# A change to a kernel

A Trainium2 kernel in raw Bass. Each change is traced through the code before it is run; then its result is given, and at the end why.

## The inputs

From the reference program:

~~~python
kernel_name = 'mk_perceiver_d1_seqx_r4_e1e522'
~~~

The reference program's inputs, by name, type and shape:

~~~text
x: float32 [64, 64, 256]
ctx_768: float32 [64, 256, 192]
L0_xattn_Wv: float32 [128, 256]
L0_xattn_bv: float32 [128]
L0_xattn_Wt: float32 [128, 192]
L0_xattn_bt: float32 [128]
L0_attn_wq: float32 [256, 256]
L0_attn_bq: float32 [256]
L0_attn_wk: float32 [256, 256]
L0_attn_bk: float32 [256]
L0_attn_wv: float32 [256, 256]
L0_attn_bv: float32 [256]
L0_attn_wo: float32 [256, 256]
L0_attn_bo: float32 [256]
L0_ffn_router_w: float32 [256, 14]
L0_ffn_w1: float32 [14, 256, 512]
L0_ffn_b1: float32 [14, 512]
L0_ffn_w2: float32 [14, 512, 256]
L0_ffn_b2: float32 [14, 256]
~~~

## The kernel

This version passes the check below. Parts that the changes do not touch are left out, as marked.

~~~python
from contextlib import ExitStack
import numpy as np
import concourse.bass as bass
from concourse import mybir
F32 = mybir.dt.float32
BF16 = mybir.dt.bfloat16
U32 = mybir.dt.uint32
I32 = mybir.dt.int32
ALU = mybir.AluOpType
ACT = mybir.ActivationFunctionType
AX = mybir.AxisListType
P = 128
B, S, D = 64, 64, 256
SC, DC, H = 256, 192, 128
NH, HD = 16, 16
E, F = 14, 512
NTOK = B * S
NT = NTOK // P
CB = DC - P
NB = NT // 2
CW = 4 * SC + 2 * SC
KC = D // P
FC = F // P
# ... lines 24 to 26 left out
HG = RG // HD
VW = 2 * (HD + 1)
W2N = 16
W2C = E * FC * D // W2N
NSLOT = NTOK // P + E - 1
# ... lines 32 to 37 left out
LN_EPS, ATT_EPS, COS_EPS = 1e-5, 1e-8, 1e-8
ZEROED, CONSTS = 8, 12
LO, HI = 8, 28
RING, RLO, RHI = 8, 12, 28
RESTS = 12
TURN = 4
GROUP = 4
DX = D + E
# ... lines 46 to 48 left out
LOG_SCALE = 2.0 ** -10
def need(engine, semaphore, value, most=None):
    if isinstance(value, int):
        if value <= 0:
            return
        if most is not None:
            value = min(value, most)
    engine.wait_ge(semaphore, value)
def run_steps(engine, step, first, last, lo=LO, hi=HI, turn=TURN):
    for i in range(first, lo):
        step(i, i % turn)
    with engine.Fori(0, (hi - lo) // turn) as n:
        for k in range(turn):
            step(n * turn + (lo + k), (lo + k) % turn)
    for i in range(hi, last):
        step(i, i % turn)
def live(t):
    return not isinstance(t, int) or 0 <= t < NT
def paired(t):
    return not isinstance(t, int) or 0 <= t < NB
def run_slots(engine, step, first, last, used_tab, begin=0):
    run_steps(engine, lambda i, k: step(i, k, (0, EVEN)), begin, EVEN + last, HEAD + 1, EVEN - 4)
# ... lines 71 to 73 left out
            step(i, i % 4, (EVEN, NSLOT))
def within(t, part):
    return not isinstance(t, int) or part[0] <= t < part[1]
def arrivals(t, slot, ring, each):
# ... lines 78 to 85 stand in the diff
            return ctx.enter_context(nc.sbuf_tensor(name, shape, dtype))
        def sem(name):
            return ctx.enter_context(nc.semaphore(name))
        w2_s = sb("w2_s", [P, E * FC * D])
        tok = sb("tok", [P, NT * D])
        ring = sb("ring", [P, 4, KC * F])
        w1_s = ring
# ... lines 93 to 103 stand in the diff
        av_s = sb("av_s", [P, KC, DX])
        wo_s = sb("wo_s", [P, KC, DX])
        woN_s = sb("woN_s", [P, KC, D])
        rt_s = sb("rt_s", [P, KC, E])
        boc_s = sb("boc_s", [P, KC])
        bor_s = sb("bor_s", [P, KC, E])
# ... lines 110 to 115 stand in the diff
        bo_s = sb("bo_s", [P, D])
        b1_s = sb("b1_s", [P, E * FC])
        ident = sb("ident", [P, P])
        ones = sb("ones", [P, P])
        ones16 = sb("ones16", [P, P], BF16)
        before16 = sb("before16", [P, P], BF16)
        mhalf = sb("mhalf", [P, 1])
        eps = sb("eps", [P, 1])
# ... lines 124 to 133 left out
        vT, vsq = (arena[:, 4096 + n * 2 * D:4096 + (n + 1) * 2 * D].rearrange("p (s j) -> p s j", s=2) for n in range(2))
        norm, rnorm, cos = (arena[:, 5120 + n * 4 * SC:5120 + (n + 1) * 4 * SC].rearrange("p (s j) -> p s j", s=2)
# ... lines 136 to 144 left out
        yout = arena[:, 3584:4608].rearrange("p (s j) -> p s j", s=4)
        slot_b2 = arena[:, 0:4 * D].rearrange("p (s j) -> p s j", s=4)
        slot_rec = sb("slot_rec", [P, 4, REC])
# ... lines 148 to 154 stand in the diff
        stats = sb("stats", [P, 2, 6])
        mv = sb("mv", [P, 2, 2, 2])
        mean = sb("mean", [P, NT])
# ... lines 158 to 186 left out
        earlier = sb("earlier", [P, E], BF16)
# ... lines 188 to 213 left out
        psum = ctx.enter_context(nc.psum_tensor("psum", [P, 8 * 512], F32))
        def bank(n, width=512):
            return psum[:, n * 512:n * 512 + width]
        fold = bank(1)[:, 400:400 + 4 * E].rearrange("p (n e) -> p n e", e=E)
        def t_bank(p, b):
# ... lines 219 to 224 stand in the diff
        rec_in = [sem(f"rec_in{n}") for n in range(4)]
        w1_in = [sem(f"w1_in{n}") for n in range(4)]
        b2_in = [sem(f"b2_in{n}") for n in range(4)]
        y_out = [sem(f"y_out{n}") for n in range(4)]
# ... lines 229 to 235 stand in the diff
            o_psum rsum_ok on_ok ov_ok dot_ok coef_ok along_ok of_ok oT_psum oT_ok wo_psum x3_ok
            bo_added stats3_raw stats3_ok vareps3_ok rstd3_ok std_ok l1_ok logit_ok
            csum_psum centre_ok bor_ok fold_psum fold_ok
# ... lines 239 to 243 left out
        s = {n: sem(n) for n in names}
        block = ctx.enter_context(nc.Block())
        @block.sync
        def _(sp):
            rest = [(wq_s[:, :, :], wqT), (wk_s[:, :, :], wkT), (av_s[:, :, 0:D], avT), (wo_s[:, :, 0:D], woT),
                    (rt_s[:, :, :], routerT), (bq_s[:, :], bq), (bk_s[:, :], bk), (b1_s[:, :], b1T),
                    (woN_s[:, :, :], woN), (boc_s[:, :], boc),
                    (bv_s[:, :], bv.broadcast_to([P, D])), (bo_s[:, :], bo.broadcast_to([P, D]))]
            def load_x(i, k):
# ... lines 253 to 258 stand in the diff
                        sp.dma_start(to, source).then_inc(s["consts_in"], 16)
# ... lines 260 to 272 stand in the diff
            sp.dma_start(routed.rearrange("(e r) c -> r e c", r=REGION)[0:P],
                         pad_rec[:, :].unsqueeze(1).broadcast_to([P, E + 1, REC])).then_inc(s["pads_out"], 16)
            sp.wait_ge(s["zeroed"], ZEROED)
            def attention_moves(i, k):
                p = k % 2
                if isinstance(i, int) and i == LO - 1:
                    sp.wait_ge(s["cos_sbuf"], NB)
                if live(i):
                    need(sp, s["s_psum"], i - 1)
                if not isinstance(i, int):
                    sp.dma_start(w2_s[:, bass.ds((i - LO) * W2C, W2C)],
                                 w2[bass.ds(i - LO, 1)].rearrange("o p j -> (o p) j")).then_inc(s["w2_in"], 16)
# ... lines 285 to 296 left out
            sp.wait_ge(s["head_ok"], 2)
            sp.wait_ge(s["pads_out"], 16)
            for r in range(RING):
                sp.wait_ge(rec_out[r], arrivals(HEADT - RING + r, r, RING, 16))
            sp.wait_ge(s["s_psum"], NT - 1)
            def load_slot(i, k, part):
                if isinstance(i, int) and i == HEAD:
                    sp.wait_ge(s["plan_ok"], 3)
                    for r in range(RING):
                        sp.wait_ge(rec_out[r], arrivals(NT - RING + r, r, RING, 16))
                e = sp.value_load(expert_tab[0:1, bass.ds(i, 1)], min_val=0, max_val=E - 1)
                at = sp.value_load(base_tab[0:1, bass.ds(i, 1)], min_val=0, max_val=E * REGION)
                def load_record():
                    need(sp, s["g_y"], i - 3)
                    need(sp, s["g_token"], i - 3)
                    sp.dma_start(slot_rec[:, k, :], routed[bass.ds(at, P), :]).then_inc(rec_in[k], 16)
                def load_w1():
                    need(sp, s["g_hT_psum"], i - 3)
                    sp.dma_start(w1_s[:, k, :], w1[bass.ds(e, 1)].rearrange("o p j -> (o p) j")).then_inc(w1_in[k], 16)
# ... lines 316 to 322 left out
                sp.dma_start(slot_b2[:, k, :], b2[bass.ds(e, 1), :].broadcast_to([P, D])).then_inc(b2_in[k], 16)
                if isinstance(i, int) and i == part[1] - 1:
                    for t in range(i - 3, i + 1):
                        sp.wait_ge(y_out[t % 4], arrivals(t, t % 4, 4, 16))
            run_slots(sp, load_slot, 0, 0, used_tab)
        @block.gpsimd
        def _(pool):
            for tile, value in ((ident, 0.0), (mhalf, -0.5), (eps, LN_EPS), (ones, 1.0)):
                pool.memset(tile[:], value).then_inc(s["first_made"], 1)
            pool.wait_ge(s["first_made"], 4)
            pool.affine_select(out=ident[:, :], in_=ident[:, :], compare_op=ALU.not_equal, fill=1.0, base=0,
                               pattern=[[-1, P]], channel_multiplier=1).then_inc(s["first_made"], 1)
# ... lines 335 to 353 left out
                    pool.wait_ge(s["zeroed"], ZEROED)
                    pool.iota(pad_rec[:, R_TOK:R_TOK + 1].bitcast(U32), [[0, 1]], base=NOWHERE, channel_multiplier=0)\
                        .then_inc(s["consts_made"], 1)
# ... lines 357 to 369 stand in the diff
                    need(pool, s["stats_ok"], b + 1)
                    pool.tensor_tensor(vareps[:, pair], mv[:, 1 - p, :, 1], eps[:, :].broadcast_to([P, 2]), ALU.add)\
                        .then_inc(s["vareps_ok"], 1)
                    pool.tensor_copy(mean[:, pair], mv[:, 1 - p, :, 0])
                    need(pool, s["vareps_ok"], b + 1)
                    pool.tensor_tensor(rstd[:, pair], vareps[:, pair], mhalf[:, :].broadcast_to([P, 2]), ALU.pow)\
                        .then_inc(s["rstd_ok"], 1)
                    need(pool, s["rstd_ok"], b + 1)
                    pool.tensor_tensor(std[:, pair], vareps[:, pair], rstd[:, pair], ALU.mult).then_inc(s["std_ok"], 1)
                if paired(j):
                    need(pool, s["cos_sbuf"], j + 1)
                    both = tok[:, bass.ds(j * 2 * D, 2 * D)]
                    pool.tensor_tensor(both, both, cos[:, q, :], ALU.add).then_inc(s["tok_sum"], 1)
                if isinstance(j, int) and -2 <= j < 6:
                    later_consts(j + 2)
            def attention_step(i, k):
# ... lines 386 to 402 left out
                if live(y):
                    need(pool, s["on_ok"], y + 1)
                    pool.tensor_tensor(ov[:, :], o_n[:, :], v_s[:, (k - 3) % 4, :], ALU.mult).then_inc(s["ov_ok"], 1)
# ... lines 406 to 421 left out
                if live(i):
                    need(pool, s["xn_ok"], i + 1)
                    pool.tensor_tensor(rows(i), rows(i), bo_s[:, :], ALU.add).then_inc(s["bo_added"], 1)
                for x in sent:
                    send(x, x % RING if isinstance(x, int) else (k - 9) % RING)
                if live(i):
                    need(pool, s["val_ok"], i + 1)
                    need(pool, s["vvsum_raw"], i)
                    pool.tensor_tensor(vv[:, :], v_s[:, k % 4, :], v_s[:, k % 4, :], ALU.mult).then_inc(s["vv_ok"], 1)
                return send
            run_steps(pool, context_step, -4, NB - 1, 6, 10)
            pool.wait_ge(s["consts_in"], 16 * RESTS)
# ... lines 434 to 439 left out
            def expert_step(i, k, part):
# ... lines 441 to 444 left out
                if within(t, part):
# ... lines 446 to 448 left out
                    pool.tensor_tensor(token_of[:, r, :], slot_rec[:, r, R_TOK:R_TOK + 1].bitcast(U32), zero_u[:, :],
                                       ALU.add).then_inc(s["g_token"], 1)
                if not within(i, part):
                    return
                if isinstance(i, int) and i == HEAD:
                    for n in range(HEAD - 3, HEAD):
                        pool.wait_ge(y_out[n % 4], arrivals(n, n % 4, 4, 16))
# ... lines 456 to 474 left out
        def _(dve):
            dve.wait_ge(s["first_made"], 5)
            def ones_of_values():
                dve.wait_ge(s["zeroed"], ZEROED)
                for q in range(2):
                    for b in range(2):
                        dve.memset(vd[0:S, q, b, :, HD:HD + 1], 1.0).then_inc(s["vd_ones"], 1)
# ... lines 482 to 499 stand in the diff
                    for h in range(2):
# ... lines 501 to 512 stand in the diff
                    for h in range(2):
# ... lines 514 to 544 stand in the diff
                    dve.wait_ge(s["fold_psum"], 1)
                    dve.tensor_copy(wo_s[:, :, D:DX], fold[:, 1:1 + KC, :]).then_inc(s["fold_ok"], 1)
                    dve.tensor_copy(lbias[:, :], fold[:, 3, :]).then_inc(s["fold_ok"], 1)
                    dve.wait_ge(s["fold_ok"], 2)
# ... lines 549 to 556 stand in the diff
                t, u, y, w, z = i + 1, i - 1, i - 3, i - 4, i - 5
                if "tile" not in parts:
                    u = y = w = NT
                r = (k - 4) % RING
# ... lines 561 to 565 left out
                done = slice(k % RING, k % RING + GROUP)
# ... lines 567 to 578 left out
                if live(w):
# ... lines 580 to 583 left out
                    dve.tensor_tensor(rec[:, r, 0:D], bank(6, D), rows(w), ALU.add).then_inc(s["x3_ok"], 1)
# ... lines 585 to 600 left out
                def normalise(t, p):
                    if isinstance(t, int):
                        need(dve, s["std_ok"], t // 2 + 1 if t < RLO else NB)
                    need(dve, s["xT_psum"], t - 1)
                    dve.tensor_scalar(xn[:, p, :], rows(t), mean[:, bass.ds(t, 1)], rstd[:, bass.ds(t, 1)],
                                      ALU.subtract, ALU.mult).then_inc(s["xn_ok"], 1)
# ... lines 607 to 630 left out
                if settle:
                    need(dve, s["ranked_ok"], of_last)
                    dve.tensor_reduce(rank[:, :], ranked[:, :, :], AX.X, ALU.add).then_inc(s["rank_ok"], GROUP)
# ... lines 634 to 637 left out
                if live(y):
                    need(dve, s["dot_ok"], y + 1)
                    need(dve, s["rvv_ok"], y + 1)
                    dve.tensor_tensor(coef[:, :], dot[:, :], rvv[:, (k - 3) % 4, :], ALU.mult).then_inc(s["coef_ok"], 1)
# ... lines 642 to 644 left out
                if settle:
                    need(dve, s["esum_ok"], of_last)
                    dve.tensor_tensor(earlier[:, :], earlier[:, :], esum[:, :], ALU.add).then_inc(s["earlier_ok"], GROUP)
# ... lines 648 to 661 left out
                if live(i):
                    need(dve, s["val_psum"], i + 1)
                    need(dve, s["along_ok"], i - 3)
                    dve.tensor_tensor(v_s[:, k % 4, :], bank(6, D), bv_s[:, :], ALU.add).then_inc(s["val_ok"], 1)
                if "finish" in aside:
                    aside["finish"]()
                if live(y):
                    need(dve, s["along_ok"], y + 1)
                    need(dve, s["oT_psum"], y - 1)
                    dve.tensor_tensor(o_f[:, (k - 3) % 2, :], o_n[:, :], along[:, :], ALU.subtract).then_inc(s["of_ok"], 1)
# ... lines 672 to 797 left out
            def normalise_slot(t, r):
                need(dve, rec_in[r], arrivals(t, r, 4, 16))
                need(dve, s["g_xT_psum"], t - 1)
                dve.tensor_scalar(xg[:, r % 2, :], slot_rec[:, r, 0:D], slot_rec[:, r, R_MEAN:R_MEAN + 1],
                                  slot_rec[:, r, R_RSTD:R_RSTD + 1], ALU.subtract, ALU.mult).then_inc(s["g_xg"], 1)
            def finish_slot(u, r):
# ... lines 804 to 806 left out
                dve.tensor_tensor(ysum[:, p, :], bank(2 + p, D), slot_b2[:, r, :], ALU.add).then_inc(s["g_ysum"], 1)
# ... lines 808 to 810 left out
                dve.scalar_tensor_tensor(yout[:, r, :], ysum[:, p, :], slot_rec[:, r, R_PROB:R_PROB + 1],
                                         slot_rec[:, r, 0:D], ALU.mult, ALU.add).then_inc(s["g_y"], 1)
# ... lines 813 to 852 left out
        @block.scalar
        def _(act):
            act.dma_start(wt_s[:, :, :], wtT).then_inc(s["wt_in"], 16)
# ... lines 856 to 880 stand in the diff
                    need(act, s["t_psum"], t + 1)
# ... lines 882 to 887 stand in the diff
                act.activation(probT[:, p, :], psum[:, 1024:2048], ACT.Copy).then_inc(s["pT_ok"], 1)
            def route_exponents(z):
                need(act, s["lcs_ok"], z + 1)
                need(act, s["lsum_ok"], z - 3)
                act.activation(expl[:, :, :], lcs[:, :, :], ACT.Exp).then_inc(s["expl_ok"], GROUP)
            def copy_output(y, q):
                need(act, s["oT_psum"], y + 1)
                need(act, s["wo_psum"], y - 1)
                act.activation(oT[:, q, :], bank(5, D), ACT.Copy).then_inc(s["oT_ok"], 1)
            def exponentiate(u, q):
                need(act, s["centred"], u + 1)
                act.activation(prob[:, q, :], prob[:, q, :], ACT.Exp, scale=HD ** -0.5).then_inc(s["exp_ok"], 1)
# ... lines 900 to 909 left out
            def attention_step(i, k):
# ... lines 911 to 940 left out
                if live(t):
                    need(act, s["xT_psum"], t + 1)
                    need(act, s["val_psum"], t - 1)
                    act.activation(xnT[:, 1 - p, :], bank(5, D), ACT.Copy).then_inc(s["xT_ok"], 1)
                if live(i):
                    spread_keys((4, 6)).then_inc(s["kd_ok"], 1)
                if live(u):
# ... lines 948 to 954 stand in the diff
            attention_step(0, 0)
            context_step(NB + 1, NB + 1)
            run_steps(act, attention_step, 1, NT, RLO)
            def copy_slot(t, q):
                need(act, s["g_xT_psum"], t + 1)
                need(act, s["g_hT_psum"], t - 1)
                act.activation(xgT[:, q, :], bank(4, D), ACT.Copy).then_inc(s["g_xT"], 1)
            def gelu_slot(i, p, e):
                need(act, s["g_hT_psum"], i + 1)
                need(act, s["g_y_psum"], i - 1)
                for f in range(FC):
                    last = act.activation(hidT[:, p, f * P:(f + 1) * P], bank(p)[:, f * P:(f + 1) * P], ACT.Gelu,
                                          bias=b1_s[:, bass.ds(e * FC + f, 1)])
# ... lines 968 to 1008 left out
            run_slots(act, expert_step, -1, 0, used_tab, LOOSE)
        @block.tensor
        def _(pe):
# ... lines 1012 to 1017 stand in the diff
                mm.then_inc(signal, 1)
            def context_step(i, k):
                t, p, n, u, q = i, k % 2, i + 1, i - 1, (k - 1) % 2
                if paired(t):
# ... lines 1022 to 1024 left out
                    else:
                        need(pe, ctx_in[k], arrivals(t, k, 4, 16))
                    need(pe, s["t_sbuf"], t - 1)
                    pe.matmul(t_bank(p, 0), wt_s[:, 0, :], ctx_in_sb[:, k, 0:2 * SC], start=True, stop=False)
                    if isinstance(i, int) and i == 0:
# ... lines 1030 to 1055 stand in the diff
                if paired(t):
                    for b in range(2):
                        r = slice(b * CB, (b + 1) * CB)
                        mm = pe.matmul(t_bank(p, b), wt_s[r, 1, :], ctx_in_sb[r, k, 4 * SC:CW], start=False, stop=True)
                    mm.then_inc(s["t_psum"], 1)
                if paired(u):
                    need(pe, s["t_sbuf"], u + 1)
                    need(pe, s["cos_sbuf"], u)
                    for b in range(2):
                        h = slice(b * S, (b + 1) * S)
                        pe.matmul(bank(2)[h, :], ones[:, h], tsq[:, q, b * 2 * SC:(b + 1) * 2 * SC], start=True, stop=True)
                    for j in range(2):
                        for b in range(2):
                            h = slice(b * S, (b + 1) * S)
# ... lines 1070 to 1094 stand in the diff
                for n in range(NPAIR):
                    mm = pe.transpose(psum[:, 1024 + n * P:1024 + (n + 1) * P], prob[:, p, n * P:(n + 1) * P],
                                      ident[:, :])
                mm.then_inc(s["pT_psum"], 1)
# ... lines 1099 to 1101 left out
            def rank_group(last):
# ... lines 1103 to 1109 left out
                for back in range(1, GROUP):
                    mm = pe.matmul(rank_ps[:, back:, :], ones16[:, :], onehot[:, 0:GROUP - back, :],
                                   start=False, stop=back == GROUP - 1)
                mm.then_inc(s["rank_psum"], GROUP)
# ... lines 1114 to 1116 left out
            def weigh_values(v, p):
# ... lines 1118 to 1120 left out
                for n in range(NPAIR):
                    for b in range(2):
                        h = slice(b * S, (b + 1) * S)
                        mm = pe.matmul(bank(7)[h, n * VW:(n + 1) * VW], probT[:, p, n * P + b * S:n * P + (b + 1) * S],
                                       vd[:, p, b, n, :], start=True, stop=True)
                mm.then_inc(s["o_psum"], 1)
            def project(y, q):
                need(pe, s["logit_ok"], y)
                need(pe, s["oT_ok"], y + 1)
                for d in range(KC):
                    mm = pe.matmul(bank(6, DX), oT[:, q, d * P:(d + 1) * P], wo_s[:, d, :], start=d == 0,
                                   stop=d == KC - 1)
                mm.then_inc(s["wo_psum"], 1)
            def attention_step(i, k):
                p, t, u, v, y, w = k % 2, i + 1, i - 1, i - 2, i - 3, i - 4
                def scores(c):
                    q = (k - 1) % 2
                    for b in range(2):
                        h = slice(b * S, (b + 1) * S)
                        for g in range(2):
                            r = slice(g * RG, (g + 1) * RG)
                            mm = pe.matmul(bank(g)[h, c * HG * S:(c + 1) * HG * S],
# ... lines 1143 to 1160 left out
                if live(i):
                    need(pe, s["xT_ok"], i + 1)
                    need(pe, s["q_ok"], i)
                    for m, weight in enumerate((wk_s, wq_s)):
                        for c in range(KC):
                            at = (m * KC + c) * P
                            for d in range(KC):
                                mm = pe.matmul(bank(4)[:, at:at + P], weight[:, d, c * P:(c + 1) * P],
                                               xnT[:, p, d * P:(d + 1) * P], start=d == 0, stop=d == KC - 1)
                    mm.then_inc(s["qk_psum"], 1)
# ... lines 1171 to 1173 left out
                if live(i):
                    need(pe, s["l1_ok"], i)
                    need(pe, s["logit_ok"], i - 3)
                    if isinstance(i, int) and i == 0:
                        pe.wait_ge(s["t_sbuf"], NB)
                    for d in range(KC):
                        mm = pe.matmul(bank(6, DX), xnT[:, p, d * P:(d + 1) * P], av_s[:, d, :], start=d == 0,
                                       stop=d == KC - 1)
                    mm.then_inc(s["val_psum"], 1)
# ... lines 1183 to 1208 left out
            pe.wait_ge(s["vnorm_sbuf"], NB)
            attention_step(1, 1)
            pe.wait_ge(s["cos_sbuf"], NB)
# ... lines 1212 to 1214 left out
            def first_layer(i, r):
# ... lines 1216 to 1219 left out
                for f in range(FC):
                    for c in range(KC):
                        mm = pe.matmul(bank(p)[:, f * P:(f + 1) * P], w1_s[:, r, c * F + f * P:c * F + (f + 1) * P],
                                       xgT[:, p, c * P:(c + 1) * P], start=c == 0, stop=c == KC - 1)
                mm.then_inc(s["g_hT_psum"], 1)
# ... lines 1225 to 1228 left out
            def second_layer(u, q, e):
                need(pe, s["g_hT"], u + 1)
                need(pe, s["g_ysum"], u - 1)
                for f in range(FC):
                    mm = pe.matmul(bank(2 + q, D), hidT[:, q, f * P:(f + 1) * P],
                                   w2_s[:, bass.ds(e * (FC * D) + f * D, D)], start=f == 0, stop=f == FC - 1)
                mm.then_inc(s["g_y_psum"], 1)
# ... lines 1236 to 1280 left out
            for n, column in enumerate((slot_e, slot_b)):
                mm = pe.transpose(bank(7)[0:1, n * P:n * P + NSLOT], column[:, :], ident[0:NSLOT, 0:NSLOT])
            mm.then_inc(s["rows_psum"], 1)
# ... lines 1284 to 1299 left out
def columns(a):
    return np.ascontiguousarray(a.reshape(-1, P).T)
def in_order(a):
    n = a.reshape(KC, 2, HG, HD, -1).transpose(1, 0, 2, 3, 4)
    return np.ascontiguousarray(n.reshape(a.shape))
def lay_out(x, ctx_768, L0_xattn_Wv, L0_xattn_bv, L0_xattn_Wt, L0_xattn_bt, L0_attn_wq, L0_attn_bq, L0_attn_wk,
            L0_attn_bk, L0_attn_wv, L0_attn_bv, L0_attn_wo, L0_attn_bo, L0_ffn_router_w, L0_ffn_w1, L0_ffn_b1,
            L0_ffn_w2, L0_ffn_b2):
    w1 = L0_ffn_w1.reshape(E, KC, P, F).transpose(0, 2, 1, 3).reshape(E, P, KC * F)
    w2 = L0_ffn_w2.reshape(E, FC, P, D).transpose(0, 2, 1, 3).reshape(E, P, FC * D)
    ctx = ctx_768.reshape(NB, 2, 2, SC, DC)
# ... lines 1311 to 1316 stand in the diff
        "wtT": np.stack([wt[:P], np.concatenate([wt[P:], wt[P:]])], axis=1),
        "xb": np.concatenate([columns(L0_xattn_bv), columns(L0_xattn_bt)], axis=1),
        "wqT": rows_first(L0_attn_wq.T, KC),
        "wkT": rows_first(L0_attn_wk.T, KC),
        "avT": rows_first(in_order(L0_attn_wv).T, KC),
        "woT": rows_first(in_order(L0_attn_wo.T), KC),
        "bq": columns(L0_attn_bq),
        "bk": columns(L0_attn_bk),
        "bv": in_order(L0_attn_bv).reshape(1, D),
        "bo": np.ascontiguousarray(L0_attn_bo.reshape(1, D)),
        "boc": columns(L0_attn_bo),
# ... lines 1328 to 1344 left out
~~~

## The check

Each version is built for the chip and then run in the instruction-level simulator with its race detector on. The run must end, and the outputs must be finite and agree with the reference within bounds. A version can fail by a data race, a semaphore race, a deadlock, NaN or inf, wrong values, a read of memory that it has not written, or a refusal by the build. The simulator fills memory that was never written with NaN and refuses most reads of bytes that still belong to an earlier tile.

## Change 1, to the kernel above

~~~diff
--- before.py
+++ after.py
@@ -78,8 +78,9 @@
     if isinstance(t, int):
         return each * (t // ring + 1)
     return (t - slot) * (each // ring) + each
-def build(nc, x, ctxT, wvT, wtT, xb, wqT, wkT, avT, woT, bq, bk, bv, bo, boc, woN, routerT, w1, w2, b1T, b2, out):
+def build(nc, x, xT, ctxT, wvT, wtT, xb, wqT, wkT, avT, woT, bq, bk, bv, bo, boc, woN, routerT, w1, w2, b1T, b2, out):
     routed = nc.dram_tensor("routed", ((E + 1) * REGION, REC), F32).ap()
+    deviations = nc.dram_tensor("deviations", (NB, P, 2), F32).ap()
     ctx = ExitStack()
     with ctx:
         def sb(name, shape, dtype=F32):
@@ -93,11 +94,12 @@
         ctx_in_sb = w2_s[:, 0:4 * CW].rearrange("p (s j) -> p s j", s=4)
         tT, tsq = (w2_s[:, 4 * CW + n * 8 * SC:4 * CW + (n + 1) * 8 * SC].rearrange("p (s j) -> p s j", s=2)
                    for n in range(2))
-        pair_xn, pair_xnT = (w2_s[:, 4 * CW + 16 * SC + n * 4 * D:4 * CW + 16 * SC + (n + 1) * 4 * D]
-                             .rearrange("p (s j) -> p s j", s=2) for n in range(2))
+        xT_s = w2_s[:, 4 * CW + 16 * SC:4 * CW + 16 * SC + 8 * D].rearrange("p (s j) -> p s j", s=4)
+        std_b = w2_s[:, 4 * CW + 16 * SC + 8 * D:4 * CW + 16 * SC + 10 * D].rearrange("p (s j) -> p s j", s=2)
         def rows(t):
             return tok[:, bass.ds(t * D, D)]
         wv_s = sb("wv_s", [P, KC, H])
+        wvc_s = sb("wvc_s", [P, KC, H])
         wt_s = sb("wt_s", [P, 2, H])
         wq_s = sb("wq_s", [P, KC, D])
         wk_s = sb("wk_s", [P, KC, D])
@@ -110,6 +112,7 @@
         lbias = sb("lbias", [P, E])
         xb_s = sb("xb_s", [P, 2])
         xbv_s, xbt_s = xb_s[:, 0:1], xb_s[:, 1:2]
+        xbs_s = sb("xbs_s", [P, 1])
         bq_s = sb("bq_s", [P, KC])
         bk_s = sb("bk_s", [P, KC])
         bv_s = sb("bv_s", [P, D])
@@ -148,7 +151,9 @@
         pair_stats = sb("pair_stats", [P, 2, 2, 6])
         pair_mv = sb("pair_mv", [P, 2, 2, 2])
         pair_vareps = sb("pair_vareps", [P, 2, 2])
-        pair_rstd = sb("pair_rstd", [P, 2, 2])
+        pair_rstd = sb("pair_rstd", [P, NT])
+        pair_rvar = sb("pair_rvar", [P, NT])
+        pair_std = sb("pair_std", [P, NT])
         vnorm = sb("vnorm", [P, 2, 2])
         xn = sb("xn", [P, 2, D])
         xnT = sb("xnT", [P, 2, D])
@@ -219,6 +224,8 @@
             return bank(4 + 2 * p + b)
         x_in = [sem(f"x_in{n}") for n in range(4)]
         ctx_in = [sem(f"ctx_in{n}") for n in range(4)]
+        xT_in = [sem(f"xT_in{n}") for n in range(4)]
+        std_in = [sem(f"std_in{n}") for n in range(2)]
         kd_in = [sem(f"kd_in{n}") for n in range(2)]
         swap_in = [sem(f"swap_in{n}") for n in range(2)]
         rec_out = [sem(f"rec_out{n}") for n in range(RING)]
@@ -229,7 +236,7 @@
         names = """
             first_made
             wv_in wt_in xb_in ctx_head_in consts_in zeroed consts_made vd_ones w2_in pads_out
-            a_stats_raw a_stats a_vareps a_rstd a_xn a_xT_psum a_xT t_psum t_sbuf v_psum v_sbuf
+            a_stats_raw a_stats a_vareps a_rstd a_std std_out t_psum t_sbuf v_psum v_sbuf vsq_ok
             vnorm_psum vnorm_sbuf dots_psum norms_kept norms_log norms_inv cos_sbuf tok_sum
             stats_raw stats_ok vareps_ok rstd_ok xn_ok xT_psum xT_ok qk_psum k_ok q_ok
             val_psum val_ok vv_ok vvsum_raw rvv_raw rvv_ok vd_ok kd_ok s_psum smax_ok centred exp_ok pT_psum pT_ok
@@ -253,6 +260,8 @@
                 need(sp, x_in[k], arrivals(i - 4, k, 4, 16))
                 sp.dma_start(tok[:, bass.ds(i * 2 * D, 2 * D)].rearrange("p (j d) -> p j d", j=2),
                              x[bass.ds(i * 2 * P, 2 * P), :].rearrange("(j p) d -> p j d", j=2)).then_inc(x_in[k], 16)
+            def load_xT(i, k):
+                sp.dma_start(xT_s[:, k], xT[bass.ds(i, 1)].rearrange("o p j -> (o p) j")).then_inc(xT_in[k], 16)
             def load_tokens(i, k):
                 if isinstance(i, int) and i == 6:
                     for to, source in rest:
@@ -260,13 +269,17 @@
                 if isinstance(i, int) and i == 0:
                     load_x(0, 0)
                     sp.dma_start(ctx_in_sb[:, 0, 0:2 * SC], ctxT[0, :, 0:2 * SC]).then_inc(s["ctx_head_in"], 16)
+                    load_xT(0, 0)
+                    sp.dma_start(ctx_in_sb[:, 0, 2 * SC:CW], ctxT[0, :, 2 * SC:CW]).then_inc(ctx_in[0], 16)
                     load_x(1, 1)
-                    sp.dma_start(ctx_in_sb[:, 0, 2 * SC:CW], ctxT[0, :, 2 * SC:CW]).then_inc(ctx_in[0], 16)
                 else:
                     need(sp, s["t_psum"], i - 3)
                     sp.dma_start(ctx_in_sb[:, k], ctxT[bass.ds(i, 1)].rearrange("o p j -> (o p) j"))\
                         .then_inc(ctx_in[k], 16)
-                if paired(i + 2):
+                    load_xT(i, k)
+                    if isinstance(i, int) and i < 4:
+                        load_x(i + 1, (k + 1) % 4)
+                if paired(i + 2) and not (isinstance(i, int) and i < 3):
                     load_x(i + 2, (k + 2) % 4)
             run_steps(sp, load_tokens, 0, NB, 8, 12)
             sp.wait_ge(s["consts_made"], CONSTS)
@@ -357,13 +370,18 @@
             def context_step(j, k):
                 n, p, q = j + 4, k % 2, k % 2
                 if paired(n):
+                    pair = bass.ds(n * 2, 2)
                     need(pool, s["a_stats"], n + 1)
-                    pool.tensor_tensor(pair_vareps[:, p], pair_mv[:, p, :, 1], eps[:, :].broadcast_to([P, 2]), ALU.add)\
+                    need(pool, s["a_std"], n - 1)
+                    pool.tensor_scalar(pair_vareps[:, p], pair_mv[:, p, :, 1], LN_EPS, 1.0 / LOG_SCALE, ALU.add, ALU.mult)\
                         .then_inc(s["a_vareps"], 1)
                     need(pool, s["a_vareps"], n + 1)
-                    need(pool, s["a_xn"], n - 1)
-                    pool.tensor_tensor(pair_rstd[:, p], pair_vareps[:, p], mhalf[:, :].broadcast_to([P, 2]), ALU.pow)\
+                    pool.tensor_tensor(pair_rstd[:, pair], pair_vareps[:, p], mhalf[:, :].broadcast_to([P, 2]), ALU.pow)\
                         .then_inc(s["a_rstd"], 1)
+                    need(pool, s["a_rstd"], n + 1)
+                    pool.tensor_tensor(pair_rvar[:, pair], pair_rstd[:, pair], pair_rstd[:, pair], ALU.mult)
+                    pool.tensor_tensor(pair_std[:, pair], pair_vareps[:, p], pair_rstd[:, pair], ALU.mult)\
+                        .then_inc(s["a_std"], 1)
                 b = j - 1
                 if paired(b):
                     pair = bass.ds(b * 2, 2)
@@ -482,18 +500,8 @@
                         dve.memset(vd[S:P, q, b, :, VW - 1:VW], 1.0).then_inc(s["vd_ones"], 1)
                 dve.memset(ends[:, :, :], 0.0).then_inc(s["vd_ones"], 1)
             def context_step(j, k):
-                v, t, n = j + 1, j + 3, j + 4
+                v, n = j + 1, j + 4
                 p, q = (k + 1) % 2, k % 2
-                def normalise():
-                    need(dve, s["a_rstd"], t + 1)
-                    need(dve, s["a_xT_psum"], t - 1)
-                    for h in range(2):
-                        made = dve.tensor_scalar(pair_xn[:, p, h * D:(h + 1) * D], rows(t * 2 + h), pair_mv[:, p, h, 0:1],
-                                                 pair_rstd[:, p, h:h + 1], ALU.subtract, ALU.mult)
-                    made.then_inc(s["a_xn"], 1)
-                opening = isinstance(j, int) and j < 0
-                if paired(t) and opening:
-                    normalise()
                 if paired(n):
                     need(dve, x_in[k], arrivals(n, k, 4, 16))
                     need(dve, s["a_vareps"], n - 1)
@@ -501,12 +509,13 @@
                         raw = dve.bn_stats(pair_stats[:, q, h], rows(n * 2 + h))
                     raw.then_inc(s["a_stats_raw"], 1)
                     need(dve, s["a_stats_raw"], n + 1)
-                if paired(t) and not opening:
-                    normalise()
-                if paired(n):
                     for h in range(2):
                         whole = dve.bn_aggr(pair_mv[:, q, h, :], pair_stats[:, q, h])
                     whole.then_inc(s["a_stats"], 1)
+                if isinstance(n, int) and n == 0:
+                    dve.wait_ge(s["csum_psum"], 1)
+                    dve.scalar_tensor_tensor(wvc_s[:, :, :], bank(0, H).unsqueeze(1).broadcast_to([P, KC, H]), -1.0 / D,
+                                             wv_s[:, :, :], ALU.mult, ALU.add).then_inc(s["centre_ok"], 1)
                 b = j - 1
                 if paired(b):
                     need(dve, s["tok_sum"], b + 1)
@@ -514,31 +523,41 @@
                         raw = dve.bn_stats(stats[:, h, :], rows(b * 2 + h))
                     raw.then_inc(s["stats_raw"], 1)
                 if paired(j):
+                    need(dve, s["vnorm_psum"], j + 1)
+                    need(dve, s["a_std"], j + 1)
+                    need(dve, s["norms_kept"], j - 1)
+                    dve.tensor_tensor(vnorm[:, q, :], bank(q)[:, 2 * P:2 * P + 2], pair_rvar[:, bass.ds(j * 2, 2)], ALU.mult)\
+                        .then_inc(s["vnorm_sbuf"], 1)
+                if paired(v):
+                    need(dve, s["v_psum"], v + 1)
+                    need(dve, s["dots_psum"], v - 1)
+                    need(dve, std_in[p], arrivals(v, p, 2, 16))
+                    if isinstance(v, int) and v == 0:
+                        dve.wait_ge(s["first_made"], 6)
+                    dve.scalar_tensor_tensor(vT[:, p, :].rearrange("f (h t) -> f h t", h=2),
+                                             std_b[:, p, :].rearrange("f (t h) -> f h t", h=2), xbs_s[:, :],
+                                             bank(p, 2 * P).rearrange("f (h t) -> f h t", h=2), ALU.mult, ALU.add)\
+                        .then_inc(s["v_sbuf"], 1)
+                if paired(j):
                     need(dve, s["dots_psum"], j + 1)
                     need(dve, s["norms_log"], j - 1)
                     need(dve, s["vnorm_sbuf"], j + 1)
                     for h in range(2):
                         kept = dve.tensor_scalar(norm[:, q, h * SC:(h + 1) * SC], bank(2)[:, h * SC:(h + 1) * SC],
-                                                 vnorm[:, q, h:h + 1], COS_EPS ** 2, ALU.mult, ALU.max)
+                                                 vnorm[:, q, h:h + 1], LOG_SCALE * COS_EPS ** 2, ALU.mult, ALU.max)
                     kept.then_inc(s["norms_kept"], 1)
-                if paired(v):
-                    need(dve, s["vnorm_psum"], v + 1)
+                if paired(b):
                     need(dve, s["stats_raw"], b + 1)
                     need(dve, s["std_ok"], b - 1)
-                    dve.tensor_copy(vnorm[:, p, :], bank(1)[:, 2 * P:2 * P + 2]).then_inc(s["vnorm_sbuf"], 1)
-                if paired(b):
-                    if isinstance(b, int):
-                        need(dve, s["stats_raw"], b + 1)
-                        need(dve, s["std_ok"], b - 1)
                     for h in range(2):
                         whole = dve.bn_aggr(mv[:, p, h, :], stats[:, h, :])
                     whole.then_inc(s["stats_ok"], 1)
                 if isinstance(v, int) and v == NB - 3:
                     dve.wait_ge(s["consts_in"], 16 * RESTS)
-                    dve.wait_ge(s["csum_psum"], 1)
+                    dve.wait_ge(s["csum_psum"], 2)
                     dve.scalar_tensor_tensor(av_s[:, :, D:DX], fold[:, 0:1, :].broadcast_to([P, KC, E]), -1.0 / D,
                                              rt_s[:, :, :], ALU.mult, ALU.add).then_inc(s["centre_ok"], 1)
-                    dve.wait_ge(s["centre_ok"], 1)
+                    dve.wait_ge(s["centre_ok"], 2)
                     dve.tensor_tensor(bor_s[:, :, :], av_s[:, :, D:DX],
                                       boc_s[:, :].unsqueeze(2).broadcast_to([P, KC, E]), ALU.mult).then_inc(s["bor_ok"], 1)
                 if isinstance(v, int) and v == NB - 2:
@@ -549,8 +568,11 @@
                 if paired(j):
                     need(dve, s["norms_inv"], j + 1)
                     need(dve, s["tok_sum"], j - 1)
-                    dve.scalar_tensor_tensor(cos[:, q, :], rnorm[:, q, :], LOG_SCALE ** 0.5, bank(3), ALU.mult, ALU.mult)\
-                        .then_inc(s["cos_sbuf"], 1)
+                    for h in range(2):
+                        c = slice(h * SC, (h + 1) * SC)
+                        made = dve.scalar_tensor_tensor(cos[:, q, c], rnorm[:, q, c], pair_rstd[:, bass.ds(j * 2 + h, 1)],
+                                                        bank(3)[:, c], ALU.mult, ALU.mult)
+                    made.then_inc(s["cos_sbuf"], 1)
                 if isinstance(j, int) and j == NB - 4:
                     ones_of_values()
             def attention_step(i, k, parts=("tile", "ranked", "lcs", "routes", "probs"), aside=()):
@@ -856,25 +878,23 @@
             act.dma_start(wv_s[:, :, :], wvT).then_inc(s["wv_in"], 16)
             act.dma_start(xb_s[:, :], xb).then_inc(s["xb_in"], 16)
             act.preload_act_table_set("natural_log_exp_and_others")
+            act.wait_ge(s["xb_in"], 16)
+            act.wait_ge(s["first_made"], 5)
+            act.activation(xbs_s[:, :], xbv_s, ACT.Copy, scale=LOG_SCALE ** 0.5).then_inc(s["first_made"], 1)
             def context_step(i, k):
-                t, p, n, q, w = i, k % 2, i + 1, (k + 1) % 2, i - 2
+                t, p, n, x, w = i, k % 2, i + 1, i + 2, i - 2
                 if paired(w):
                     need(act, s["norms_kept"], w + 1)
                     need(act, s["cos_sbuf"], w - 1)
-                    act.activation(rnorm[:, p, :], norm[:, p, :], ACT.Ln, scale=LOG_SCALE).then_inc(s["norms_log"], 1)
+                    act.activation(rnorm[:, p, :], norm[:, p, :], ACT.Ln).then_inc(s["norms_log"], 1)
                     need(act, s["norms_log"], w + 1)
                     act.activation(rnorm[:, p, :], rnorm[:, p, :], ACT.Exp, scale=-0.5).then_inc(s["norms_inv"], 1)
-                if paired(t):
-                    if isinstance(i, int) and i == 0:
-                        act.wait_ge(s["xb_in"], 16)
-                    need(act, s["v_psum"], t + 1)
-                    need(act, s["dots_psum"], t - 1)
-                    act.activation(vsq[:, p, :], bank(1, 2 * P), ACT.Square, bias=xbv_s)
-                    act.activation(vT[:, p, :], bank(1, 2 * P), ACT.Identity, bias=xbv_s).then_inc(s["v_sbuf"], 1)
-                if paired(n):
-                    need(act, s["a_xT_psum"], n + 1)
-                    need(act, s["v_psum"], n - 1)
-                    act.activation(pair_xnT[:, q, :], bank(0), ACT.Copy).then_inc(s["a_xT"], 1)
+                def square():
+                    need(act, s["v_sbuf"], t + 1)
+                    need(act, s["vnorm_psum"], t - 1)
+                    act.activation(vsq[:, p, :], vT[:, p, :], ACT.Square).then_inc(s["vsq_ok"], 1)
+                if paired(t) and not (isinstance(t, int) and t == 0):
+                    square()
                 if isinstance(n, int) and n == NB:
                     attention_step(-1, 3)
                 if paired(t):
@@ -882,6 +902,18 @@
                     both = psum[:, (4 + 2 * p) * 512:(6 + 2 * p) * 512]
                     act.activation(tT[:, p, :], both, ACT.Identity, bias=xbt_s)
                     act.activation(tsq[:, p, :], both, ACT.Square, bias=xbt_s).then_inc(s["t_sbuf"], 1)
+                if isinstance(t, int) and t == 0:
+                    square()
+                if paired(n):
+                    m = 1 - p
+                    need(act, s["std_out"], arrivals(n, 0, 1, 16))
+                    need(act, s["v_sbuf"], n - 1)
+                    act.dma_start(std_b[:, m, :], deviations[bass.ds(n, 1)].rearrange("o p h -> o (p h)").broadcast_to([P, 2 * P]))\
+                        .then_inc(std_in[m], 16)
+                if paired(x):
+                    need(act, s["a_std"], x + 1)
+                    act.dma_start(deviations[bass.ds(x, 1)].rearrange("o p h -> (o p) h"), pair_std[:, bass.ds(x * 2, 2)])\
+                        .then_inc(s["std_out"], 16)
             def copy_probabilities(v, p):
                 need(act, s["pT_psum"], v + 1)
                 need(act, s["o_psum"], v - 1)
@@ -948,7 +980,7 @@
                     exponentiate(u, (k - 1) % 2)
                 if live(u):
                     spread_values(u, (k - 1) % 2, (k - 1) % 4)
-            run_steps(act, context_step, -1, NB, 4, 12)
+            run_steps(act, context_step, -2, NB, 4, 12)
             context_step(NB, NB)
             act.wait_ge(s["consts_in"], 16 * RESTS)
             act.wait_ge(s["vd_ones"], 9)
@@ -1012,6 +1044,10 @@
             pe.wait_ge(s["first_made"], 5)
             for n in range(12):
                 pe.matmul(bank(7, P), ident[:, :], ones[:, :], start=True, stop=True)
+            pe.wait_ge(s["wv_in"], 16)
+            for c in range(KC):
+                mm = pe.matmul(bank(0, H), ones[:, :], wv_s[:, c, :], start=c == 0, stop=c == KC - 1)
+            mm.then_inc(s["csum_psum"], 1)
             def turn(tile, source, signal):
                 for c in range(KC):
                     mm = pe.transpose(tile[:, c * P:(c + 1) * P], source[:, c * P:(c + 1) * P], ident[:, :])
@@ -1030,26 +1066,24 @@
                         pe.wait_ge(ctx_in[0], 16)
                     pe.matmul(t_bank(p, 1), wt_s[:, 0, :], ctx_in_sb[:, k, 2 * SC:4 * SC], start=True, stop=False)
                     if isinstance(i, int) and i == 0:
-                        pe.wait_ge(s["wv_in"], 16)
-                    need(pe, s["a_xT"], t + 1)
-                    need(pe, s["vnorm_sbuf"], t)
-                    need(pe, s["v_sbuf"], t)
+                        pe.wait_ge(s["centre_ok"], 1)
+                    need(pe, xT_in[k], arrivals(t, k, 4, 16))
+                    need(pe, s["vnorm_sbuf"], t - 1)
+                    need(pe, s["v_sbuf"], t - 1)
                     if isinstance(t, int) and t == NB - 2:
                         pe.wait_ge(s["bor_ok"], 1)
                     if isinstance(t, int) and t == NB - 1:
                         pe.wait_ge(s["fold_ok"], 2)
                     for c in range(KC):
-                        mm = pe.matmul(bank(1, 2 * P), wv_s[:, c, :], pair_xnT[:, p, c * 2 * P:(c + 1) * 2 * P],
+                        mm = pe.matmul(bank(p, 2 * P), wvc_s[:, c, :], xT_s[:, k, c * 2 * P:(c + 1) * 2 * P],
                                        start=c == 0, stop=c == KC - 1)
                     mm.then_inc(s["v_psum"], 1)
-                if paired(n):
-                    need(pe, s["a_xn"], n + 1)
-                    need(pe, s["a_xT"], n)
-                    for c in range(KC):
-                        for h in range(2):
-                            mm = pe.transpose(bank(0)[:, (2 * c + h) * P:(2 * c + h + 1) * P],
-                                              pair_xn[:, q, h * D + c * P:h * D + (c + 1) * P], ident[:, :])
-                    mm.then_inc(s["a_xT_psum"], 1)
+                if paired(u):
+                    need(pe, s["vsq_ok"], u + 1)
+                    for j in range(2):
+                        mm = pe.matmul(bank(q)[:, 2 * P + j:2 * P + j + 1], vsq[:, q, j * P:(j + 1) * P], ones[:, 0:1],
+                                       start=True, stop=True)
+                    mm.then_inc(s["vnorm_psum"], 1)
                 if isinstance(n, int) and n == NB:
                     pe.wait_ge(s["t_sbuf"], NB - 1)
                     attention_step(-1, 3)
@@ -1070,25 +1104,19 @@
                             mm = pe.matmul(bank(3)[h, j * SC:(j + 1) * SC], vT[:, q, j * P + b * S:j * P + (b + 1) * S],
                                            tT[:, q, (2 * b + j) * SC:(2 * b + j + 1) * SC], start=True, stop=True)
                     mm.then_inc(s["dots_psum"], 1)
-                if paired(t):
-                    need(pe, s["v_sbuf"], t + 1)
-                    if isinstance(t, int) and t == NB - 3:
-                        pe.wait_ge(s["consts_in"], 16 * RESTS)
+                if isinstance(t, int) and t == NB - 3:
+                    pe.wait_ge(s["consts_in"], 16 * RESTS)
+                    for a in range(KC):
+                        mm = pe.matmul(fold[:, 0, :], ones[:, :], rt_s[:, a, :], start=a == 0, stop=a == KC - 1)
+                    mm.then_inc(s["csum_psum"], 1)
+                if isinstance(t, int) and t == NB - 2:
+                    for d in range(KC):
                         for a in range(KC):
-                            mm = pe.matmul(fold[:, 0, :], ones[:, :], rt_s[:, a, :], start=a == 0, stop=a == KC - 1)
-                        mm.then_inc(s["csum_psum"], 1)
-                    if isinstance(t, int) and t == NB - 2:
-                        for d in range(KC):
-                            for a in range(KC):
-                                pe.matmul(fold[:, 1 + d, :], woN_s[:, a, d * P:(d + 1) * P], av_s[:, a, D:DX], start=a == 0,
-                                          stop=a == KC - 1)
-                        for a in range(KC):
-                            mm = pe.matmul(fold[:, 3, :], ones[:, :], bor_s[:, a, :], start=a == 0, stop=a == KC - 1)
-                        mm.then_inc(s["fold_psum"], 1)
-                    for j in range(2):
-                        mm = pe.matmul(bank(1)[:, 2 * P + j:2 * P + j + 1], vsq[:, p, j * P:(j + 1) * P], ones[:, 0:1],
-                                       start=True, stop=True)
-                    mm.then_inc(s["vnorm_psum"], 1)
+                            pe.matmul(fold[:, 1 + d, :], woN_s[:, a, d * P:(d + 1) * P], av_s[:, a, D:DX], start=a == 0,
+                                      stop=a == KC - 1)
+                    for a in range(KC):
+                        mm = pe.matmul(fold[:, 3, :], ones[:, :], bor_s[:, a, :], start=a == 0, stop=a == KC - 1)
+                    mm.then_inc(s["fold_psum"], 1)
             def turn_probabilities(v, p):
                 need(pe, s["exp_ok"], v + 1)
                 need(pe, s["pT_ok"], v)
@@ -1311,6 +1339,7 @@
     wt = L0_xattn_Wt.T
     return {
         "x": np.ascontiguousarray(x.reshape(NTOK, D)),
+        "xT": np.ascontiguousarray(x.reshape(NB, 2 * P, KC, P).transpose(0, 3, 2, 1).reshape(NB, P, KC * 2 * P)),
         "ctxT": np.concatenate([ctx[..., :P].transpose(0, 4, 2, 1, 3).reshape(NB, P, 4 * SC),
                                 ctx[..., P:].transpose(0, 2, 4, 1, 3).reshape(NB, P, 2 * SC)], axis=2),
         "wvT": rows_first(L0_xattn_Wv.T, KC),
~~~

### Trace

1. Hunks in order.
- `build` gains `xT`; a DRAM scratch `deviations` (16,128,2) is added.
- `pair_xn`/`pair_xnT` inside `w2_s` become `xT_s` (4 slots of 512) and `std_b` (2 slots of 256); `wvc_s` and `xbs_s` are new.
- `pair_rstd` grows to [P,NT]; `pair_rvar` and `pair_std` are new.
- Semaphores `xT_in[4]`, `std_in[2]`, `a_std`, `std_out`, `vsq_ok` arrive; `a_xn`, `a_xT_psum`, `a_xT` go.
- SP loads xT, and the `load_x` order changes.
- Pool scales the variance and makes rvar and std.
- DVE loses `normalise`, and gains wvc, `vnorm` times rvar, `vT`, and a per-half `cos`.
- ACT makes `xbs_s`, squares `vT`, and moves std through DRAM.
- PE sums `wv_s` into bank 0, puts v in bank `p`, puts vnorm of `u` in bank `q`, and moves the fold matmuls out of the `v_sbuf` guard.
- `lay_out` adds `xT`.

2. Space and overlay. `xT_s` runs 10240 to 12288 and `std_b` 12288 to 12800, inside `w2_s` (14*4*256 = 14336). SP waits `cos_sbuf` NB at i = LO-1 before the loop's w2 loads, so the last readers are done. The growth elsewhere is about 1.4 KiB; the total cannot be formed from the printed lines.

3. Does the algebra hold? Pool forms (var+eps)*1024, so `pair_rstd` is rstd/32, `pair_std` is 32*std and `pair_rvar` is rstd²/1024. `xbs_s` is bv/32, so `vT` = Wc·x + bv*std, which is std*v. `vnorm` is |v|²/1024, and the floor is scaled by the same `LOG_SCALE`. The Ln/Exp pair gives 32/(|t||v|). `cos` multiplies by rstd/32 and std*v·t, which is the cosine dot. Subtracting the column sum over D from `wv_s` equals subtracting the mean from x. Values agree.

4. Layout. `xT` is [NB, P, KC*256] with token h*128+t, and `bank(p,256)` is read as `(h t)`. `deviations` stores t*2+h, and `std_b` is viewed as `(t h) -> h t`. These match. The dict order x, xT, ctxT matches the signature.

5. SP trips. i=0 loads x0, the ctx head, xT0, the ctx rest, x1. i=1 loads x2, i=2 x3, i=3 x4 and x5, i=4 x6. Each is loaded once. Is xT slot k free at i=4? SP needs `t_psum` 1, and PE issues the v matmuls of step 0 before the `t_psum` increment. The Trainium skill, on TensorE, states that matmuls complete in program order, so the slot has been read.

6. std through DRAM. ACT i=-2 stores 0 after `a_std` 1. At i=-1 it waits `std_out` 16, loads 0 into `std_b[0]`, then stores 1. At i=0 it waits 32 and loads 1. Load n waits 16*(n+1) while exactly n+1 stores have been issued, so no partial increments of a later store can fill the count. The load into slot n%2 waits `v_sbuf` n-1, hence v n-2 has been consumed. DVE's `arrivals(v, p, 2, 16)` gives 16, 16, 32, and in a loop (v-p)*8+16, the same values. Closed.

7. Startup. PE waits `wv_in`, sums into bank 0 and sets `csum_psum` 1. DVE at n=0 waits for it and writes `wvc_s` (one PSUM input); PE waits `centre_ok` 1 before v 0 overwrites bank 0. ACT raises `first_made` to 6 only after seeing 5, and DVE waits 6 at v=0. No printed wait is ambiguous.

8. Can the steady state lock? Take DVE j=5. `vnorm_psum` 6 comes from PE t=6, which needs `vsq_ok` 6 from ACT i=5, which needs `v_sbuf` 6 from DVE j=4. `std_in` for v=6 comes from ACT i=5, before its `a_std` 8 wait. `dots_psum` 6 needs `t_sbuf` 6 (ACT i=5) and `cos_sbuf` 5. `norms_inv` 6 comes first in ACT i=7, and ACT i=6 ends on `a_std` 9, which is Pool j=4's opening part. No cycle. At ACT i=0 the square comes after tT, and `v_sbuf` 1 needs only load 0. At the end u=15 falls at PE t=16, a step the old dots needed too; its call is left out.

9. Buffer reuse. `vT[p]` is rewritten after `dots_psum` v-1; PE's dots of v-2 follow its vnorm, which waited `vsq_ok`, so ACT's read is done too. `vsq` waits `vnorm_psum` t-1. `pair_vareps` waits `a_std` n-1, and `pair_mv` waits `a_vareps` n-1. rvar has no increment of its own, but the std after it does, and each Q7 core works in FIFO order on its own partitions.

10. PSUM banks 0 and 1 in the ordinary steps. v(t) in bank t%2 waits `vnorm_sbuf` t-1, so vnorm t-2 has been read from that bank. vnorm of u in bank u%2 waits `vsq_ok` u+1, so DVE has read v(u). Ordered.

11. The fold is in bank 1, columns 400 to 455. The old block ran under `need(pe, s["v_sbuf"], t + 1)`, so the bank's v reader had finished. Now it is bare: `if isinstance(t, int) and t == NB - 3:` waits only `consts_in`. At t=13, p=1, so v 13 went to bank 1 in the same PE step. DVE reads `bank(p, 2 * P)`, which is bank 1, at j=12 and then raises `v_sbuf` to 14. Does PE wait for that before writing `fold[:, 0, :]`? Its waits on DVE and ACT in step 13 are `v_sbuf` 12, `vnorm_sbuf` 12, `vsq_ok` 13 (so `v_sbuf` 13), `t_sbuf` 12 and then 13, and `cos_sbuf` 12 (DVE j=11). None reaches `v_sbuf` 14. A PE write and a DVE read of one bank, all partitions, are left without an order.

12. t=14 again: vnorm of u=13 is written to bank 1, and DVE reads `bank(q)[:, 2 * P:2 * P + 2]` at j=13, giving `vnorm_sbuf` 14. PE then writes `fold[:, 1..3]`, having waited `vnorm_sbuf` 13, `cos_sbuf` 13 and `bor_ok`, all satisfied before that read. It is a second unordered pair in bank 1. The later sides are guarded: DVE's fold reads end before `bor_ok` and `fold_ok` 2, which PE waits for.

13. How real is the pair? The columns differ, but the skill's PSUM page says a bank is guarded by bank × quadrant, not by address, and that a TensorE write against a VectorE read collides there. In time, the dots of u=12 lie between, so DVE's short read probably ends first; a check that needs actual overlap could miss it.

14. Weighing: values, slots, semaphores and progress close on the printed lines. The one open fault is bank 1 at t=13, then t=14, where the fold lost its `v_sbuf` wait. A detector that works by ordering should report a PSUM bank conflict; one that works by overlap may let it pass. The forecast is a data race, with real doubt.

Verdict before the run: it fails with a data race (chance of passing: 45 in 100).

### Result

The version failed with a data race.

~~~text
PsumBankConflict: PSUM bank conflict (core 0): DVE READ(psum) and the earlier PE WRITE(psum) both use PSUM bank 1, partitions 0-31, and nothing orders them: the earlier instruction is PE instruction #204 and engine DVE is only synchronized with PE instructions through #194.
Prior Instruction I-6885 :  PE Matmult out=[dt.float32@psum_set+912:[[4096, 128], [1, 14]]] in=[dt.float32@rt_s_set+14:[[28, 128], [1, 14]], dt.float32@ones_set:[[128, 128], [1, 128]]] start_tensor_calc=False stop_tensor_calc=True tile_size=(128, 128) tile_position=(0, 0)  update:S[csum_psum]++1
Current Instruction I-2878 : DVE TensorScalarPtr wait:S[std_in1]>=112 out=[dt.float32@arena_set+4352:[[10560, 128], [1, 256]]] in=[dt.float32@w2_s_set+12544:[[14336, 128], [1, 2], [2, 128]], dt.float32@xbs_s_set:[[1, 128], [1, 1]], dt.float32@psum_set+512:[[4096, 128], [1, 256]]] op0=AluOpType.mult reverse0=False op1=AluOpType.add reverse1=False apply_transpose=False is_tensor_scalar_addr=False is_scalar_tensor_tensor=True is_tensor_tensor_scan=False negate_second_output=False  update:S[v_sbuf]++1
~~~

## Trying a fix

Steps 11 and 12 hold. PE #204 writes `fold[:, 0, :]` (psum+912, bank 1); the DVE read of psum+512, waiting `std_in1` 112, is v 13, ordered only through PE #194. The fold needs `v_sbuf` 14, and the t=14 fold needs `vnorm_sbuf` 14.

~~~diff
--- before.py
+++ after.py
@@ -1106,4 +1106,5 @@
                     mm.then_inc(s["dots_psum"], 1)
                 if isinstance(t, int) and t == NB - 3:
+                    pe.wait_ge(s["v_sbuf"], NB - 2)
                     pe.wait_ge(s["consts_in"], 16 * RESTS)
                     for a in range(KC):
@@ -1111,4 +1112,5 @@
                     mm.then_inc(s["csum_psum"], 1)
                 if isinstance(t, int) and t == NB - 2:
+                    pe.wait_ge(s["vnorm_sbuf"], NB - 2)
                     for d in range(KC):
                         for a in range(KC):
~~~

Both DVE reads of bank 1 now precede the fold writes. DVE raises `v_sbuf` 14 before it waits for `csum_psum` 2, and `vnorm_sbuf` 14 before it waits for `fold_psum`; both rest on PE work already issued, so no cycle forms. No space is added. The message came at v 13, so earlier steps ran clean. The remaining risk is the tail, where vnorm 15 moved to PE step 16 among lines left out. Chance of passing: 84 in 100.

The patched version passed the check.

The run confirms that the two waits together end the conflict and that the tail, the forecast's remaining risk over left-out lines, does not lock; the patched version was not run on a chip. The patch cures the fault: each fold write now follows the DVE's read of bank 1. It gives up only PE's freedom to run ahead at t=13 and t=14. No run tested the `vnorm_sbuf` hunk alone.

## Why change 1 failed

The deciding rule is on the Trainium skill's PSUM page: engines are kept apart per bank and quadrant, even at disjoint columns. Before the change `need(pe, s["v_sbuf"], t + 1)` headed the fold's block, and `need(pe, s["vnorm_sbuf"], t)` stood before the v matmuls; the change dropped the first and lowered the second to `t - 1`. By that page a chip would be harmed wherever the accesses overlap in time: `PSUM_COLLISION` and mostly wrong data for the reader.

The trace in hindsight. Step 11 decided it, and its counts hold against the message.

Step 8 is false in its wording where it says "`v_sbuf` 1 needs only load 0"; that DVE instruction also waits for `v_psum` 1 and `first_made` 6. No cycle follows from it.

Step 13's "DVE's short read probably ends first" was a guess, and the message lists the PE write as the earlier instruction. Its doubt whether the check needs real overlap is settled: the message objects that "nothing orders them".

Step 12's second pair follows from the printed waits but was never reported, because the run stopped at the first; the patched version orders it too. Step 2's total and step 8's last call rested on left-out lines.

To carry over. When work that shares a PSUM bank is moved out of a block, list the waits that headed the block and check that each access of another engine to the same bank and quadrant, read or write, is still ordered with the moved accesses, even at disjoint columns. Do the same for each wait whose count the change lowers.
